# Query-side input path moved from TensorE transposes to blocked loads with VectorE 32×32 transposes, with PSUM bank choices and step order rearranged around it

A Trainium2 kernel in Tile, reviewed for correctness before it was run.

## The reference

~~~python
import numpy as np
import jax
import jax.numpy as jnp
def _softmax(x, axis=-1):
    return jax.nn.softmax(x, axis=axis)
def _gelu(x):
    return jax.nn.gelu(x, approximate=True)
def _silu(x):
    return jax.nn.silu(x)
def _sigmoid(x):
    return jax.nn.sigmoid(x)
def _layernorm(x, axis=-1, eps=1e-05):
    m = jnp.mean(x, axis=axis, keepdims=True)
    v = jnp.var(x, axis=axis, keepdims=True)
    return (x - m) / jnp.sqrt(v + eps)
def _scatter_add(tgt, idx, src, axis=0):
    return tgt.at[idx].add(src)
def _segment_sum(src, seg, n):
    return jax.ops.segment_sum(src, seg, n)
kernel_name = 'mk_xattn_seq_d1_seqx_r4_088bf2'
def setup_inputs(seed: int=0):
    np.random.seed(seed)
    _w = jnp.asarray
    def _rec_inputs():
        import jax
        import jax.numpy as jnp
        _rk = jax.random.key(seed)
        x = -0.000719 + 1.001 * jax.random.normal(jax.random.fold_in(_rk, 1), (8, 112, 320), jnp.float32)
        _lenS = 112 - jax.random.randint(jax.random.fold_in(_rk, 7), (8,), 0, max(1, 112 // 4) + 1, jnp.int32)
        _lenS2 = 375 - jax.random.randint(jax.random.fold_in(_rk, 8), (8,), 0, max(1, 375 // 4) + 1, jnp.int32)
        _ctx_2048P = jax.random.normal(jax.random.fold_in(_rk, 11), (8, 16, 512), jnp.float32)
        _ctx_2048c = jax.random.dirichlet(jax.random.fold_in(_rk, 511), 0.3 * jnp.ones((16,), jnp.float32), (8, 375))
        _ctx_2048t = jnp.einsum('bsk,bkd->bsd', _ctx_2048c, _ctx_2048P)
        _ctx_2048t = _ctx_2048t * jax.lax.rsqrt(jnp.mean(jnp.square(_ctx_2048t)) + 1e-12) * 0.953939
        ctx_2048 = 0.00257118 + 0.99863 * (_ctx_2048t + 0.3 * jax.random.normal(jax.random.fold_in(_rk, 611), (8, 375, 512), jnp.float32))
        fside_S_0 = jax.random.uniform(jax.random.fold_in(_rk, 12), (112,), jnp.float32, 0.0, 0.999706)
        return (x, ctx_2048, fside_S_0)
    x, ctx_2048, fside_S_0 = _rec_inputs()
    def _L0_xattn_setup():
        import jax, jax.numpy as jnp
        import numpy as np
        HEADS = 20
        NUM_TOKENS = 4
        IP_SCALE = 1.0
        SEM_SCALE = 0.5
        RESCALE = 1.0
        EPS = 1e-12
        def _l2norm(x, axis=-1):
            n = jnp.sqrt(jnp.sum(x * x, axis=axis, keepdims=True))
            return x / jnp.maximum(n, EPS)
        key = jax.random.key(seed)
        ks = jax.random.split(key, 10)
        B, S, C = (2, 256, 320)
        T, E = (81, 512)
        inp = {'hidden_states': jax.random.normal(ks[0], (B, S, C), jnp.float32), 'encoder_hidden_states': jax.random.normal(ks[1], (B, T, E), jnp.float32), 'spatial_mask': jax.random.uniform(ks[2], (S,), jnp.float32), 'W_q': jax.random.normal(ks[3], (C, C), jnp.float32) * C ** (-0.5), 'W_k': jax.random.normal(ks[4], (E, C), jnp.float32) * E ** (-0.5), 'W_v': jax.random.normal(ks[5], (E, C), jnp.float32) * E ** (-0.5), 'W_k_ip': jax.random.normal(ks[6], (E, C), jnp.float32) * E ** (-0.5), 'W_v_ip': jax.random.normal(ks[7], (E, C), jnp.float32) * E ** (-0.5), 'W_out': jax.random.normal(ks[8], (C, C), jnp.float32) * C ** (-0.5), 'b_out': jnp.zeros((C,), jnp.float32)}
        return inp
    _L0_xattn_all = _L0_xattn_setup()
    _L0_xattn_in = {k: v for k, v in _L0_xattn_all.items() if k in ('W_q', 'W_k', 'W_v', 'W_k_ip', 'W_v_ip', 'W_out', 'b_out')}
    del _L0_xattn_all
    return {'x': x, 'ctx_2048': ctx_2048, 'fside_S_0': fside_S_0, 'L0_xattn_W_q': _L0_xattn_in['W_q'], 'L0_xattn_W_k': _L0_xattn_in['W_k'], 'L0_xattn_W_v': _L0_xattn_in['W_v'], 'L0_xattn_W_k_ip': _L0_xattn_in['W_k_ip'], 'L0_xattn_W_v_ip': _L0_xattn_in['W_v_ip'], 'L0_xattn_W_out': _L0_xattn_in['W_out'], 'L0_xattn_b_out': _L0_xattn_in['b_out']}
def reference(x, ctx_2048, fside_S_0, L0_xattn_W_q, L0_xattn_W_k, L0_xattn_W_v, L0_xattn_W_k_ip, L0_xattn_W_v_ip, L0_xattn_W_out, L0_xattn_b_out):
    import jax
    import jax.numpy as jnp
    def _L0_xattn_ref(hidden_states, encoder_hidden_states, spatial_mask, W_q, W_k, W_v, W_k_ip, W_v_ip, W_out, b_out):
        import jax, jax.numpy as jnp
        import numpy as np
        HEADS = 20
        NUM_TOKENS = 4
        IP_SCALE = 1.0
        SEM_SCALE = 0.5
        RESCALE = 1.0
        EPS = 1e-12
        def _l2norm(x, axis=-1):
            n = jnp.sqrt(jnp.sum(x * x, axis=axis, keepdims=True))
            return x / jnp.maximum(n, EPS)
        B, S, C = hidden_states.shape
        H = HEADS
        Dh = C // H
        attn_scale = Dh ** (-0.5)
        residual = hidden_states
        text_ehs = encoder_hidden_states[:, :-NUM_TOKENS]
        ip_ehs = encoder_hidden_states[:, -NUM_TOKENS:]
        def heads(x):
            return x.reshape(B, -1, H, Dh).transpose(0, 2, 1, 3)
        q = heads(hidden_states @ W_q)
        k_t = heads(text_ehs @ W_k)
        v_t = heads(text_ehs @ W_v)
        scores_t = jnp.einsum('bhsd,bhtd->bhst', q, k_t) * attn_scale
        probs_t = jax.nn.softmax(scores_t, axis=-1)
        text_out = jnp.einsum('bhst,bhtd->bhsd', probs_t, v_t)
        text_out = text_out.transpose(0, 2, 1, 3).reshape(B, S, C)
        k_ip = heads(ip_ehs @ W_k_ip)
        v_ip = heads(ip_ehs @ W_v_ip)
        attn_scores = jnp.einsum('bhsd,bhnd->bhsn', q, k_ip) * attn_scale
        qsem = jnp.einsum('bhst,bte->bhse', probs_t, text_ehs)
        qsem = _l2norm(qsem)
        ip_n = _l2norm(ip_ehs)
        sem = jnp.einsum('bhse,bne->bhsn', qsem, ip_n)
        sem = jax.lax.stop_gradient(sem)
        fused = attn_scores + SEM_SCALE * sem
        probs_ip = jax.nn.softmax(fused, axis=-1)
        probs_ip = probs_ip * spatial_mask[None, None, :, None]
        ip_out = jnp.einsum('bhsn,bhnd->bhsd', probs_ip, v_ip)
        ip_out = ip_out.transpose(0, 2, 1, 3).reshape(B, S, C)
        out = text_out + IP_SCALE * ip_out
        out = out @ W_out + b_out
        out = out + residual
        return out / RESCALE
    x = _L0_xattn_ref(x, ctx_2048, fside_S_0, L0_xattn_W_q, L0_xattn_W_k, L0_xattn_W_v, L0_xattn_W_k_ip, L0_xattn_W_v_ip, L0_xattn_W_out, L0_xattn_b_out)
    return x
_drawn_inputs = setup_inputs
def setup_inputs(seed=0):
    import zlib
    import numpy as np
    out = dict(_drawn_inputs(seed))
    spreads = {'L0_xattn_b_out': (0.0, 0.1)}
    factors = {}
    for name, (base, spread) in spreads.items():
        noise = np.random.default_rng([zlib.crc32(name.encode()), seed]).standard_normal(out[name].shape)
        drawn = base * np.exp(spread * noise) if base else spread * noise
        out[name] = jnp.asarray(drawn.astype(out[name].dtype))
    for name, factor in factors.items():
        out[name] = (out[name] * factor).astype(out[name].dtype)
    return out
~~~

## The kernel before

This version passed the check below.

Parts that the change does not touch are left out, as marked.

~~~python
from contextlib import ExitStack
import concourse.bass as bass
import concourse.tile as tile
from concourse import mybir
from concourse.masks import make_identity
from concourse._compat import with_exitstack
F32 = mybir.dt.float32
AF = mybir.ActivationFunctionType
ALU = mybir.AluOpType
AX = mybir.AxisListType
HEADS = 20
NIP = 4
SEM_SCALE = 0.5
EPS = 1e-12
@with_exitstack
def kernel_body(
    ctx: ExitStack,
    tc: tile.TileContext,
    x: bass.AP,
    ehs: bass.AP,
    smask: bass.AP,
    w_q: bass.AP,
# ... lines 23 to 29 left out
):
    nc = tc.nc
    P = 128
    B, S, C = x.shape
    T, E = ehs.shape[1:]
    H = HEADS
    D = C // H
    TT = T - NIP
    NT = (T + P - 1) // P
    TP = NT * P
    NE = E // P
    HC = P // D
    NC = (C + P - 1) // P
    CP = NC * P
    FULL = C // P
    REST = C - FULL * P
    RG = 32
    HN = H * NIP
    VW = NIP + 1 + D
    UW = TT + VW
    UV = UW - D
    SCALE = D ** -0.5
    N = B * NIP
    LEAD = 2
    GROUP = 4
    NG = H // GROUP
    BLK = TP // RG
    QN = P // RG
    WC = [UW - c * P for c in range(NT)]
    GCOL = [sum(WC[:c]) for c in range(NT + 1)]
    GW = GCOL[NT]
    UCOL = QN * GW
    BLOCKS = [[0, 1, 2, 3], [6, 7, 4, 5], [10, 8, 11, 9]]
    PLACE = {j: (c, q) for c, js in enumerate(BLOCKS) for q, j in enumerate(js)}
    assert (H, D, NC, NT, P) == (20, 16, 3, 3, 128) and RG == 2 * D
    groups = [[i * HC + 2 * a + r for a in range(GROUP)] for i in range(2) for r in range(2)]
    groups.append([2 * HC + a for a in range(GROUP)])
    const = ctx.enter_context(tc.tile_pool(name="const", bufs=1))
    io = ctx.enter_context(tc.tile_pool(name="io", bufs=2))
    work = ctx.enter_context(tc.tile_pool(name="work", bufs=2))
    small = ctx.enter_context(tc.tile_pool(name="small", bufs=3))
    dram = ctx.enter_context(tc.tile_pool(name="dram", bufs=2, space=bass.MemoryType.DRAM))
    ps_qd = ctx.enter_context(tc.tile_pool(name="ps_qd", bufs=4, space=bass.MemoryType.PSUM))
    ps_sc = ctx.enter_context(tc.tile_pool(name="ps_sc", bufs=2, space=bass.MemoryType.PSUM))
    ps_mm = ctx.enter_context(tc.tile_pool(name="ps_mm", bufs=2, space=bass.MemoryType.PSUM))
    def bank(name, spare=False):
        if spare:
            return ps_sc.tile([P, 512], F32, tag="sc", name=name)
        return ps_mm.tile([P, 512], F32, tag="mm", name=name)
    engines = {mybir.EngineType.PE, mybir.EngineType.SP, mybir.EngineType.DVE}
    ctx.enter_context(tc.manual_schedule(engines=engines))
    prologue = ctx.enter_context(ExitStack())
    prologue.enter_context(tc.manual_schedule())
    x_sb = const.tile([S, B, C], F32, tag="x_sb", name="x_sb")
    wq_sb = const.tile([P, NC, CP], F32, tag="wq_sb", name="wq_sb")
    wk_sb = const.tile([P, NE, CP], F32, tag="wk_sb", name="wk_sb")
    wv_sb = const.tile([P, NE, C + REST], F32, tag="wv_sb", name="wv_sb")
    wkip_sb, wvip_sb = (
        work.tile([P, NIP, H, D], F32, tag="vipb", name=name).rearrange("p e h d -> p e (h d)")
        for name in ("wkip_sb", "wvip_sb")
    )
    wo_sb = const.tile([P, NC, C], F32, tag="wo_sb", name="wo_sb")
    ip_sb = const.tile([N, E], F32, tag="ip_sb", name="ip_sb")
    sm_sb = const.tile([S, 1], F32, tag="sm_sb", name="sm_sb")
    bias_sb = const.tile([S, C], F32, tag="bias_sb", name="bias_sb")
    def load_channels(eng, t, w):
        eng.dma_start(t[:, :FULL, :C], w[: FULL * P, :].rearrange("(i p) f -> p i f", p=P))
        eng.dma_start(t[:REST, FULL, :C], w[FULL * P :, :])
    def load_embed(eng, t, w):
        eng.dma_start(t[:, :, :C], w.rearrange("(p e) f -> p e f", e=NE))
    def spread(eng, t):
        v = t[:, :, FULL * P :].rearrange("p k (a r d) -> p k a r d", r=2, d=D)
        for a in (3, 2, 1):
            eng.tensor_copy(v[:, :, a, 0, :], v[:, :, a // 2, a % 2, :])
        eng.memset(v[:, :, :, 1, :], 0.0)
    def chunk(t, e):
        return t.rearrange("t (p e) -> t e p", e=NE)[:, e, :]
    def load_ctx(b):
        ct = io.tile([P, NT, E], F32, tag="ct", name=f"ct_{b}")
        if b >= LEAD:
            v = ct.rearrange("p c e -> p (c e)").rearrange("p (j f) -> p j f", f=P)
            full = TT // RG
            nc.gpsimd.memset(v[:, full, :], 0.0)
            for a in range(QN):
                nc.sync.dma_start(
                    v[a * RG : (a + 1) * RG, :full, :],
                    ehs[b, : full * RG, a * P : (a + 1) * P].rearrange("(j i) f -> i j f", i=RG),
                )
            for a in range(QN):
                nc.sync.dma_start(
                    v[a * RG : a * RG + TT - full * RG, full, :],
                    ehs[b, full * RG : TT, a * P : (a + 1) * P],
                )
            return v
        for c in range(NT):
            rows = min(P, T - c * P)
            some = rows - rows % 16
            nc.sync.dma_start(ct[:some, c, :], ehs[b, c * P : c * P + some, :])
            if some < rows:
                nc.sync.dma_start(ct[some:rows, c, :], ehs[b, c * P + some : c * P + rows, :])
        return ct
    loaded = {0: load_ctx(0)}
    nc.scalar.dma_start(ip_sb, ehs[:, TT:, :])
    wv_in = work.tile([P, BLK, P], F32, tag="xgT", name="wv_in")
    wv_in = wv_in.rearrange("p j k -> p (j k)")[:, : NE * C].rearrange("p (e f) -> p e f", f=C)
    load_embed(nc.sync, wv_in, w_v)
    nc.sync.dma_start(x_sb[:, 0, :], x[0])
    load_channels(nc.sync, wq_sb, w_q)
    load_embed(nc.sync, wk_sb, w_k)
    loaded[1] = load_ctx(1)
    ident = const.tile([P, P], F32, tag="ident", name="ident")
    make_identity(nc, ident)
    nc.gpsimd.memset(wq_sb[REST:, FULL, :], 0.0)
    half = const.tile([P, NT, P], F32, tag="half", name="half")
    nc.gpsimd.memset(half, 1.0)
    for c, js in enumerate(BLOCKS):
        for q, j in enumerate(js):
            nc.gpsimd.memset(
                half[q * RG : (q + 1) * RG, c, (j - c * QN) * RG : (j - c * QN + 1) * RG], 0.5
            )
    hmask = const.tile([P, HC], F32, tag="hmask", name="hmask")
    nc.vector.tensor_reduce(
        hmask, ident.rearrange("p (h d) -> p h d", d=D), AX.X, ALU.add
    )
    nc.vector.tensor_scalar_mul(hmask, hmask, SCALE)
    emask = const.tile([P, 2], F32, tag="emask", name="emask")
# ... lines 156 to 158 left out
    ug = const.tile([P, GCOL[NT]], F32, tag="ug", name="ug")
    for c in range(NT):
        nc.gpsimd.memset(ug[:, GCOL[c + 1] - D - 1 : GCOL[c + 1] - D], 1.0)
        nc.gpsimd.memset(ug[:, GCOL[c + 1] - D : GCOL[c + 1]], 0.0)
    NX = 2
    x_ring = []
    for i in range(NX):
        xt = const.tile([P, QN, TP], F32, tag=f"xg_{i}", name=f"xg_{i}")
        nc.gpsimd.memset(xt, 0.0)
        x_ring.append(xt)
    attn_ring = []
    for i in range(2):
        attn_ring.append(const.tile([S, CP], F32, tag=f"attn_{i}", name=f"attn_{i}"))
    k3 = const.tile([P, NT, GROUP, 2, D], F32, tag="k3", name="k3")
    def more_constants():
        nc.gpsimd.memset(k3[:, :, :, 1, :], 0.0)
        nc.gpsimd.memset(wo_sb[REST:, FULL, :], 0.0)
        for at in attn_ring:
            nc.gpsimd.memset(at[:, C:], 0.0)
    ipT = const.tile([P, NE, N], F32, tag="ipT", name="ipT")
    ipnT = const.tile([P, NE, N], F32, tag="ipnT", name="ipnT")
    kip = const.tile([P, NC, N], F32, tag="kip", name="kip")
    kipb = const.tile([P, NC, HC, NIP], F32, tag="kipb", name="kipb")
    vipd = dram.tile([N, C], F32, tag="vipd", name="vipd", bufs=1)
    vipx = dram.tile([2, H, NIP, C], F32, tag="vipx", name="vipx", bufs=1)
# ... lines 184 to 194 left out
    def normalised_prompts():
        sq = work.tile([N, E], F32, tag="ipn", name="ipsq", bufs=1)
        ss = small.tile([N, 1], F32, tag="ipss", name="ipss", bufs=1)
# ... lines 198 to 202 left out
        rn = small.tile([N, 1], F32, tag="iprn", name="iprn", bufs=1)
        nc.scalar.activation(rn, ss, AF.Sqrt)
        nc.vector.reciprocal(rn, rn)
        ipn = work.tile([N, E], F32, tag="ipn", name="ipn", bufs=1)
        nc.vector.tensor_scalar(ipn, ip_sb, rn, 0.5, op0=ALU.mult, op1=ALU.mult)
        yield
        for src, dst, n in ((ipn, ipnT, "n"), (ip_sb, ipT, "r")):
            ps = bank(f"ps_ipT{n}")
            for e in range(NE):
                nc.tensor.transpose(
                    ps[:, e * N : (e + 1) * N], chunk(src, e), ident[:N, :N]
                )
            nc.vector.tensor_copy(
# ... lines 216 to 218 left out
    def prompt_projections():
        both = work.tile([2 * N, CP], F32, tag="ipkv", name="ipkv", bufs=1)
        kp = both[:N]
        last = kp[:, FULL * P :].rearrange("n (a r d) -> n a r d", r=2, d=D)
        nc.gpsimd.memset(last[:, :, 1, :], 0.0)
        ps = bank("ps_ipkv")
        for e in range(NE):
            for i, w in enumerate((wkip_sb, wvip_sb)):
                nc.tensor.matmul(
                    ps[i * N : (i + 1) * N, :C],
                    ipT[:, e, :],
# ... lines 230 to 232 left out
                )
        nc.scalar.copy(kp[:, : FULL * P], ps[:N, : FULL * P])
        nc.scalar.copy(
            last[:, :, 0, :], ps[:N, FULL * P : C].rearrange("n (a d) -> n a d", d=D)
        )
        nc.scalar.copy(both[N : 2 * N, :C], ps[N : 2 * N, :C])
        yield
        ps = bank("ps_kip")
        for i in range(NC):
            nc.tensor.transpose(
                ps[:, i * N : (i + 1) * N], kp[:, i * P : (i + 1) * P], ident[:N, :N]
            )
        nc.scalar.copy(kip, ps[:, : NC * N].rearrange("p (i n) -> p i n", n=N))
        for i in range(NC):
            nc.vector.tensor_tensor(
                kipb[:, i],
# ... lines 249 to 252 left out
        yield
        nc.sync.dma_start(vipd, both[N : 2 * N, :C])
        yield
    queries = {}
    pairs = [[0]] + [list(range(b, min(b + 2, B))) for b in range(1, B, 2)]
    def project_queries(bs):
        n = len(bs)
        end = bs[0] == B - 1
        xT = work.tile([P, NC, 2 * S], F32, tag="xT", name=f"xT_{bs[0]}", bufs=1)
        qm = work.tile([P, NC, 2, 2 * S], F32, tag="qm", name=f"qm_{bs[0]}", bufs=2)
        qT = const.tile([P, NC, S], F32, tag="qT", name="qT") if bs[0] == 0 else None
        for j, b in enumerate(bs):
            queries[b] = (qT, qm, j)
        nc.gpsimd.memset(xT[REST:, FULL, :], 0.0)
        for i in range(NC):
            cn = min(P, C - i * P)
            if bs[0] == 0:
                ps = ps_qd.tile([P, 512], F32, tag="qd", name=f"ps_x_0_{i}")
            else:
                ps = bank(f"ps_x_{bs[0]}_{i}", spare=i > 0)
            for j, b in enumerate(bs):
                nc.tensor.transpose(
                    ps[:cn, j * S : (j + 1) * S], x_sb[:, b, i * P : i * P + cn], ident[:S, :S]
                )
            nc.scalar.copy(xT[:cn, i, : n * S], ps[:cn, : n * S])
            yield
        for i in range(NC):
            if end and i == FULL:
                ps = ps_qd.tile([P, 512], F32, tag="qd", name=f"ps_q_{bs[0]}_{i}")
            else:
                ps = bank(f"ps_q_{bs[0]}_{i}")
            for j in range(NC):
                nc.tensor.matmul(
                    ps[:, : n * S],
                    wq_sb[:, j, i * P : (i + 1) * P],
                    xT[:, j, : n * S],
                    start=(j == 0),
                    stop=(j == NC - 1),
                )
            for r in range(2 if i < FULL else 1):
                nc.vector.tensor_scalar_mul(
                    qm[:, i, r, : n * S], ps[:, : n * S], emask[:, r : r + 1]
                )
            if qT is not None:
                nc.scalar.copy(qT[:, i, :], ps[:, :S])
            yield
    st = {}
# ... lines 300 to 302 left out
    def begin(b):
        s = st[b] = dict(ct=loaded.pop(b))
        s["ctxT"] = work.tile([P, NE, TP], F32, tag="ctxT", name=f"ctxT_{b}")
        if b < LEAD:
            nc.gpsimd.memset(s["ctxT"][:, :, T:], 0.0)
        s["kT"] = work.tile([P, NC, T], F32, tag="kT", name=f"kT_{b}")
        s["k3"] = k3
        s["vd"] = dram.tile([TP, C], F32, tag="vd", name=f"vd_{b}")
        s["u"] = work.tile([P, UCOL], F32, tag="u", name=f"u_{b}")
        s["vr"] = work.tile([P, BLK, NG, D], F32, tag="vr", name=f"vr_{b}")
        s["ipl"] = work.tile([S, H, NIP], F32, tag="ipl", name=f"ipl_{b}")
        s["ss"] = work.tile([S, H], F32, tag="ss", name=f"ss_{b}")
        s["pvs"] = work.tile([S, H, VW], F32, tag="pvs", name=f"pvs_{b}")
# ... lines 316 to 325 left out
    def transposed_context(b):
# ... lines 327 to 329 left out
        if b >= LEAD:
            for c in range(NT):
                some = slice(c * QN, (c + 1) * QN)
                nc.vector.transpose(
                    ctxT[:, :, c * P : (c + 1) * P].rearrange("p e (j i) -> p j e i", i=RG),
                    ct[:, some, :].rearrange("p j (k e) -> p j e k", e=NE),
                )
                yield
            return
        for c in range(NT):
            rows = min(P, TT - c * P)
            if b > 0 and c < 2:
                ps = ps_qd.tile([P, 512], F32, tag="qd", name=f"ps_c_{b}_{c}")
# ... lines 343 to 368 left out
    def first_gram():
        ctxT = st[0]["ctxT"]
        banks = []
        for c in range(NT):
            banks.append(ps_qd.tile([P, 512], F32, tag="qd", name=f"ps_g_0_{c}"))
# ... lines 374 to 388 left out
    def doubled(ps, c, mask):
        t0 = c * P
        k = min(P, TT - t0)
        g = ug[:, GCOL[c] : GCOL[c] + T - t0]
        nc.scalar.mul(g, ps, 2.0)
        nc.gpsimd.tensor_tensor(g[:, :k], g[:, :k], mask[:, :k], ALU.mult)
    def gram_banks(b):
        st["ps_g", b] = ps = [bank(f"ps_g_{b}_{c}") for c in range(2)]
        for n, t in enumerate(ps):
            cleared(t, n + 1)
    def gram(b):
        ctxT = st[b]["ctxT"]
        nc.gpsimd.tensor_copy(ctxT[:, :, TT:T], ipnT[:, :, b * NIP : (b + 1) * NIP])
        ps = st.pop(("ps_g", b))
        ps.append(ps[1][:, 2 * P :])
        todo = []
        for q in range(QN):
            begun = 0
            for c in range(NT):
                for e in range(NE):
                    todo.append((begun, c, q, e))
                    begun += T - BLOCKS[c][q] * RG
        todo.sort()
        first = max(n for n, (_, c, _, _) in enumerate(todo) if c == 0)
        for n, (_, c, q, e) in enumerate(todo):
            j = BLOCKS[c][q]
            nc.tensor.matmul(
                ps[c][q * RG : (q + 1) * RG, j * RG - c * P : T - c * P],
                ctxT[:, e, j * RG : (j + 1) * RG],
                ctxT[:, e, j * RG : T],
                start=(e == 0),
                stop=(e == NE - 1),
            )
            if n == first:
                doubled(ps[0][:, :T], 0, half[:, 0])
                yield
        for c in range(1, NT):
            doubled(ps[c][:, : T - c * P], c, half[:, c])
            yield
    def gram_to_groups(b, blocks, eng=nc.sync):
        for q in blocks:
            for a in range(GROUP):
                eng.dma_start(
                    st[b]["u"][a * RG : (a + 1) * RG, q * GW : (q + 1) * GW],
                    ug[q * RG : (q + 1) * RG, :],
                )
    def keys(b):
        s = st[b]
        if b > 0:
            nc.gpsimd.tensor_copy(s["kT"][:, :, TT:], kip[:, :, b * NIP : (b + 1) * NIP])
        for i in range(NC):
            ps = bank(f"ps_k_{b}_{i}", spare=0 < b < B - 1 and i == FULL)
            if 0 < b < B - 1 and i == FULL:
                for c in range(NT):
                    rows = min(P, TT - c * P)
                    nc.tensor.transpose(
                        ps[:, c * P : c * P + rows],
                        s["k3"][:rows, c].rearrange("p a r d -> p (a r d)"),
                        ident[:rows, :rows],
                    )
                nc.scalar.copy(s["kT"][:, i, :TT], ps[:, :TT])
                yield
                return
            for e in range(NE):
                nc.tensor.matmul(
                    ps[:, :TT],
                    wk_sb[:, e, i * P : (i + 1) * P],
# ... lines 456 to 458 left out
                )
            nc.scalar.copy(s["kT"][:, i, :TT], ps[:, :TT])
            yield
    def last_keys(b, ps):
        s = st[b]
        for e in range(NE):
            if e == NE // 2:
                yield
            nc.tensor.matmul(
                ps[:, :TT],
                wk_sb[:, e, FULL * P :],
# ... lines 470 to 472 left out
            )
        nc.scalar.copy(s["kT"][:, FULL, :TT], ps[:, :TT])
        yield
    def values(b):
        s = st[b]
        s["vext"] = work.tile([P, NT, C + REST], F32, tag="vext", name=f"vext_{b}", bufs=1)
        ctxT, vext = s["ctxT"], s["vext"]
        w = C + REST if 0 < b < B - 1 else C
        for c in range(NT):
            ps = bank(f"ps_v_{b}_{c}")
            for e in range(NE):
                nc.tensor.matmul(
                    ps[:, :w],
                    ctxT[:, e, c * P : (c + 1) * P],
# ... lines 487 to 489 left out
                )
            nc.scalar.copy(vext[:, c, :w], ps[:, :w])
            if w > C and c == NT - 1:
                nc.gpsimd.tensor_copy(
                    s["k3"][:, :, :, 0, :],
                    vext[:, :, C:].rearrange("p c (a d) -> p c a d", d=D),
                )
            yield
    def values_to_dram(b, eng, c0=0, c1=NT):
        eng.dma_start(
            st[b]["vd"][c0 * P : c1 * P].rearrange("(c p) x -> p c x", p=P),
# ... lines 501 to 510 left out
    def prompt_values(b):
        st[b]["vip"] = work.tile([P, NIP, H, D], F32, tag="vipb", name=f"vip_{b}")[:S]
# ... lines 513 to 524 left out
    def load_prompt_values_by_head():
        t = io.tile([P, NT, E], F32, tag="ct", name="bd")
# ... lines 527 to 543 left out
    def placed(b, g, chunks=range(NT)):
        s = st[b]
        for c in chunks:
# ... lines 547 to 549 left out
            nc.gpsimd.tensor_copy(v, dealt(b, c, s["vr"][:, c * QN : (c + 1) * QN, g, :]))
    def prompt_logits(b):
        s = st[b]
        qT = queries[b][0]
# ... lines 554 to 566 left out
    def scores(b, g, a, early=False, ps=None):
# ... lines 568 to 570 left out
        if early and (g + a // 2) % 2:
            ps = ps_qd.tile([P, 512], F32, tag="qd", name=f"ps_s_{b}_{g}_{a}")
        elif ps is None:
            ps = ps_sc.tile([P, 512], F32, tag="sc", name=f"ps_s_{b}_{g}_{a}")
# ... lines 575 to 583 left out
    def home(b, g):
        if b == B - 1 and g == 1:
            t = io.tile([P, NT, E], F32, tag="ct", name=f"p_{b}_{g}").rearrange("p c e -> p (c e)")
        elif b == B - 1 and g == 3:
            t = wv_sb.rearrange("p e f -> p (e f)")
        else:
            return work.tile([S, GROUP, TT], F32, tag="p", name=f"p_{b}_{g}", bufs=3)
        return t[:S, : GROUP * TT].rearrange("p (a t) -> p a t", t=TT)
    def probabilities(b, g, a, hold=False):
        s = st[b]
        ps = s.pop(("sc", g, a))
        nmx = small.tile([S, 1], F32, tag="nmx", name=f"nmx_{b}_{g}_{a}", bufs=4)
# ... lines 596 to 606 left out
    def transposed(b, g):
        xg = x_ring[(b * NG + g) % NX]
        xT = work.tile([P, BLK, P], F32, tag="xgT", name=f"xgT_{b}_{g}")
# ... lines 610 to 616 left out
    def multiplied(b, g):
# ... lines 618 to 620 left out
        for a in range(GROUP):
            if b == B - 1 and g % 2:
                banks.append(bank(f"ps_qd_{b}_{g}_{a}", spare=a > 1))
            else:
                banks.append(ps_qd.tile([P, 512], F32, tag="qd", name=f"ps_qd_{b}_{g}_{a}"))
# ... lines 626 to 641 left out
    def shared(b, g, n):
        s = st[b]
        some = list(enumerate(zip(groups[g], s["qd", g])))[:n]
        if b == B - 1:
            t = work.tile([P, NE, TP], F32, tag="ctxT", name=f"shared_{b}_{g}")
            prods = [t[:S, a, :TT] for a, _ in some]
        else:
            t = work.tile([S, NIP, H, D], F32, tag="wv", name=f"shared_{b}_{g}", bufs=1)
# ... lines 650 to 663 left out
    def reduced(b, g, a0=0, a1=GROUP):
        s = st[b]
        for a, (h, ps) in list(enumerate(zip(groups[g], s["qd", g])))[a0:a1]:
            junk = small.tile([S, TT], F32, tag="junk", name=f"junk_{b}_{h}", bufs=1)
# ... lines 668 to 681 left out
    def finish(b, heads=(0, H), bd=None):
# ... lines 683 to 687 left out
        def sm(name):
            return small.tile([S, H], F32, tag=name, name=f"{name}_{b}_{h0}", bufs=1)[:, :n]
        def sm4(name):
            return small.tile([S, H, NIP], F32, tag=name, name=f"{name}_{b}_{h0}", bufs=1)[:, :n]
# ... lines 692 to 694 left out
        if "xb" not in s:
            s["xb"] = work.tile([S, C], F32, tag="xb", name=f"xb_{b}", bufs=1)
# ... lines 697 to 738 left out
        if bd is not None:
# ... lines 740 to 743 left out
            wT = work.tile([P, NE, TP], F32, tag="ctxT", name=f"wT_{b}")[:, 0, :S]
            if n < H:
                nc.gpsimd.memset(wT[n * NIP : HN], 0.0)
            nc.scalar.copy(wT[: n * NIP], ps[: n * NIP, :S])
            yield
            ps = bank(f"ps_a_{b}_{h0}")
            if b == B - 2:
                warm(ps, 3)
            for i in range(i0, i1):
                o = ps[:, i * S : (i + 1) * S]
                nc.tensor.matmul(
                    o, attn[:, i * P : (i + 1) * P], ident[:S, :S], start=True, stop=False
                )
                nc.tensor.matmul(
                    o,
                    bd[:HN, i * P : (i + 1) * P],
                    wT[:HN],
                    start=False,
                    stop=True,
                )
            yield
            aT = work.tile([P, NC, S], F32, tag="aT", name=f"aT_{b}_{h0}")
            nc.scalar.copy(
                aT[:, i0:i1], ps[:, i0 * S : i1 * S].rearrange("p (i s) -> p i s", s=S)
            )
            yield
            s["o"] = bank(f"ps_o_{b}", spare=True)
            for i in range(i0, i1):
                nc.tensor.matmul(
                    s["o"][:S, :C], aT[:, i, :], wo_sb[:, i, :], start=(i == 0), stop=(i == NC - 1)
                )
            if h1 < H:
                yield
                return
            yield
        else:
            yield from prompt_sums_and_projection(b, s, eng, part, n, h0, i0, i1, w, attn, ah)
        ob = work.tile([S, C], F32, tag="ob", name=f"ob_{b}", bufs=1)
        nc.vector.tensor_tensor(ob, s["o"][:S, :C], s["xb"], ALU.add)
        yield
        nc.sync.dma_start(out[b], ob)
        del st[b]
        yield
    def prompt_sums_and_projection(b, s, eng, part, n, h0, i0, i1, w, attn, ah):
        wv = work.tile([S, NIP, H, D], F32, tag="wv", name=f"wv_{b}_{h0}", bufs=1)[:, :, :n]
        eng.tensor_tensor(
            wv,
            s["vip"][:, :, part],
            w.rearrange("p h n -> p n h").unsqueeze(3).to_broadcast([S, NIP, n, D]),
            ALU.mult,
        )
        eng.tensor_tensor(wv[:, :2], wv[:, :2], wv[:, 2:], ALU.add)
        eng.tensor_tensor(ah, ah, wv[:, 0], ALU.add)
        eng.tensor_tensor(ah, ah, wv[:, 1], ALU.add)
        yield
        ps = bank(f"ps_a_{b}_{h0}", spare=True)
        for i in range(i0, i1):
            nc.tensor.transpose(
                ps[:, i * S : (i + 1) * S], attn[:, i * P : (i + 1) * P], ident[:S, :S]
            )
        aT = work.tile([P, NC, S], F32, tag="aT", name=f"aT_{b}_{h0}")
        nc.scalar.copy(
            aT[:, i0:i1], ps[:, i0 * S : i1 * S].rearrange("p (i s) -> p i s", s=S)
        )
        yield
        s["o"] = bank(f"ps_o_{b}")
        ps = s["o"]
        for i in range(i0, i1):
            nc.tensor.matmul(
                ps[:S, :C], aT[:, i, :], wo_sb[:, i, :], start=(i == 0), stop=(i == NC - 1)
            )
        yield
    def projected_prompts(bd):
        k0 = FULL * HC * NIP
        k = HN - k0
        ps = bank("ps_bT", spare=True)
        nc.tensor.matmul(
            ps[:REST, :k],
            bd[k0:HN, FULL * P : C],
            ident[k0:HN, k0:HN],
            start=True,
            stop=True,
        )
        bT = work.tile([P, NC, S], F32, tag="aT", name="bT")
        nc.scalar.copy(bT[:REST, 0, :k], ps[:REST, :k])
        yield
        ps = bank("ps_bw", spare=True)
        nc.tensor.matmul(
            ps[:k, :C], bT[:REST, 0, :k], wo_sb[:REST, FULL, :], start=True, stop=True
        )
        bw = work.tile([S, NIP, H, D], F32, tag="wv", name="bw", bufs=1)
        bw = bw.rearrange("p n h d -> p n (h d)")[:k, 0, :]
        nc.scalar.copy(bw, ps[:k, :C])
        st[B - 1]["bw"] = bw
        yield
    def last_heads(b):
        s = st[b]
        h0, n = FULL * HC, GROUP
        part = slice(h0, H)
        def sm(name, *shape):
            return small.tile([S, n, *shape], F32, tag=f"{name}l", name=f"{name}_last", bufs=1)
# ... lines 845 to 873 left out
        aT = work.tile([P, NC, S], F32, tag="aT", name=f"aT_{b}_{h0}")
        nc.scalar.copy(aT[:, FULL, :], ps[:, :S])
        nc.vector.tensor_reduce(sx, ex, AX.X, ALU.add)
        nc.vector.reciprocal(rx, sx)
        nc.vector.scalar_tensor_tensor(w, ex, sm_sb, over_ip(rx), ALU.mult, ALU.mult)
        yield
        k = n * NIP
        ps = bank(f"ps_wT_{b}_{h0}")
        nc.tensor.transpose(ps[:k, :S], w.rearrange("s h n -> s (h n)"), ident[:S, :S])
        wT = small.tile([S, S], F32, tag="wTl", name="wT_last", bufs=1)
        nc.scalar.copy(wT[:k], ps[:k, :S])
        yield
        nc.tensor.matmul(
            s["o"][:S, :C], aT[:, FULL, :], wo_sb[:, FULL, :], start=False, stop=False
        )
        nc.tensor.matmul(s["o"][:S, :C], wT[:k], s["bw"], start=False, stop=True)
        yield
        ob = work.tile([S, C], F32, tag="xb", name=f"ob_{b}", bufs=1)
        nc.vector.tensor_tensor(ob, s["o"][:S, :C], s["xb"], ALU.add)
        nc.sync.dma_start(out[b], ob)
        del st[b]
        yield
# ... lines 896 to 906 left out
    def between(b, g):
        nb = b + 1
        new = nb < B
        first = [bs for bs in pairs if bs[0] == (nb if b == 0 else nb + 1)]
        rest = [bs for bs in pairs if bs[0] == nb]
        if g == 0:
            if new:
                run(("g", nb), lambda: gram(nb), 2)
            if new:
                run(("g", nb), None)
            if b == 0:
                run(("v", nb), None)
            if b > 0 and new:
                run(("f", b - 1), lambda: finish(b - 1))
        if g == 1:
            if new:
                run(("v", nb), lambda: values(nb), 1 if b == 0 else 2)
            if b == 0:
                run(("pp",), prompt_projections)
            for bs in first if b == 0 else ():
                run(("q", bs[0]), lambda: project_queries(bs), 3)
        if g == 2 and new:
            run(("v", nb), None)
            run(("k", nb), lambda: keys(nb))
            for bs in first if b == 0 else ():
                run(("q", bs[0]), None)
        if g == 2 and b > 0 and new:
            run(("f", b - 1), None, 2)
        if g == 3:
            if new:
                run(("k", nb), None, 1)
            if b > 0 and new:
                run(("f", b - 1), None)
            for bs in first if b > 0 else ():
                run(("q", bs[0]), lambda: project_queries(bs), 3)
            if b == 0:
                run(("t", b), lambda: prompt_logits(b))
            for bs in rest:
                run(("q", bs[0]), None)
        if g < NT and nb + 1 < B:
            run(("c", nb + 1), lambda: transposed_context(nb + 1))
        if g == 4:
            if b > 0 and new:
                run(("f", b - 1), None, 2)
            if nb < B - 1:
                run(("k", nb), None, 1)
            for bs in (first if b > 0 else []) + (rest if b < B - 2 else []):
                run(("q", bs[0]), None)
    prompts = normalised_prompts()
    context = transposed_context(0)
    products = first_gram()
    next(prompts)
    awake(4)
    next(context)
    awake(3)
    next(context)
    next(products)
    next(prompts)
    next(context)
    order_values()
    drain(products)
    nc.scalar.preload_act_table(AF.Exp)
    gram_to_groups(0, range(QN - 1))
    run(("v", 0), lambda: values(0))
    run(("q", 0), lambda: project_queries(pairs[0]), 3)
    gram_to_groups(0, (QN - 1,), nc.scalar)
    run(("v", 0), None, 2)
    values_to_dram(0, nc.scalar)
    values_to_groups(0)
    spread(nc.gpsimd, wq_sb)
    nc.gpsimd.tensor_copy(wv_sb[:, :, C:], wk_sb[:, :, FULL * P : C])
    spread(nc.gpsimd, wk_sb)
    run(("q", 0), None)
    run(("k", 0), lambda: keys(0))
    run(("q", 0), None)
    for a in range(GROUP):
        scores(0, 0, a, early=True)
        probabilities(0, 0, a)
    drain(transposed_context(1))
    run(("q", 0), None)
    run(("k", 0), None)
    for a in range(GROUP):
        scores(0, 1, a, early=True)
        probabilities(0, 1, a)
    load_embed(nc.sync, wkip_sb, w_k_ip)
    load_embed(nc.sync, wvip_sb, w_v_ip)
    placed(0, 0)
    transposed(0, 0)
    load_next(2)
    run(("k", 0), None)
    run(("v", 1), lambda: values(1))
    more_constants()
    prologue.close()
    def load_x(b0, b1):
        nc.sync.dma_start(x_sb[:, b0:b1, :], x[b0:b1].rearrange("b s c -> s b c"))
    def load_rest(n):
        if n == 0:
            load_x(1, 3)
        elif n == 2:
            load_channels(nc.sync, wo_sb, w_out)
        elif n == 3:
            nc.sync.dma_start(sm_sb, smask.unsqueeze(1))
            nc.sync.dma_start(bias_sb, b_out.partition_broadcast(S))
        elif n == NG:
            load_x(3, 5)
        elif n == 2 * NG:
            load_x(5, B)
    def ahead(n):
        c, d = steps[n + LEAD : n + LEAD + 2]
        if steps[n] == (B - 2, NG - 2):
            todo = ((c, 2, 3), (c, 0, 1), (d, 2, 3))
        elif steps[n] == (B - 2, NG - 1):
            todo = ((c, 0, 1), (d, 2, 3), (d, 0, 1))
        else:
            todo = ((c, 2, 3), (c,), (c, 0, 1))
        return [[(t[0], a) for a in t[1:]] for t in todo]
    ctx.enter_context(tc.manual_schedule(engines=engines | {mybir.EngineType.Activation}))
    for n, (b, g) in enumerate(steps[:-NG]):
        now, more, then = ahead(n)
        for j, _ in enumerate(multiplied(b, g)):
            if j == 0:
                for c, a in now:
                    scores(*c, a)
                    probabilities(*c, a)
                for c, a in more:
                    scores(*c, a, ps=bank(f"ps_s_{c[0]}_{c[1]}_{a}"))
                    probabilities(*c, a, hold=True)
            if j == 6:
                for c, a in then:
                    scores(*c, a)
            if j == 2:
                if g == 0:
# ... lines 1039 to 1042 left out
                if 1 <= g <= 3:
                    gram_to_groups(b + 1, {1: (0,), 2: (2,), 3: (3,)}[g])
                if g in (1, 2) and b > 0:
                    run(("f", b - 1), None)
        value_sums(b, g)
        if g == 2 and b > 0:
            run(("f", b - 1), None)
        for c, a in then:
            probabilities(*c, a)
        if n == len(steps) - NG - 1:
            sums = shared(b, g, GROUP // 2)
            next(sums)
            reduced(b, g, 2)
        else:
            reduced(b, g)
        placed(*steps[n + 1])
        if g == 0 and b > 1:
            run(("f", b - 2), None)
        load_rest(n)
# ... lines 1062 to 1065 left out
        elif g == 3:
            values_to_groups(b + 1)
        if g in (2, 3) and b == 0:
            run(("pp",), None)
        if (b, g) == (B - 3, 1):
            prompt_values_by_head()
        if (b, g) == (B - 2, 1):
            bd = load_prompt_values_by_head()
        if g == NG - 1 and b < B - 2:
            prompt_values(b)
        between(b, g)
        if g == 1:
            values_to_dram(b + 1, nc.sync, 0, 2)
        if g == 2:
            values_to_dram(b + 1, nc.sync, 2)
    ctx.enter_context(
        tc.manual_schedule(
# ... lines 1083 to 1091 left out
    for g in range(NG):
# ... lines 1093 to 1099 left out
        for j, _ in enumerate(multiplied(b, g)):
# ... lines 1101 to 1108 left out
            if g == 1 and j in (2, 3):
                for a in ((3, 2), (1, 0))[j - 2]:
                    ps = ps_qd.tile([P, 512], F32, tag="qd", name=f"ps_s_{b}_{NG - 1}_{a}")
# ... lines 1112 to 1168 left out
_INS = [
# ... lines 1170 to 1180 left out
_OUTS = [((8, 112, 320), "float32")]
def kernel(**inputs):
# ... lines 1183 to 1189 left out
    for name in _INS:
        a = _np.ascontiguousarray(inputs[name])
        arrays[f"in_{name}_dram"] = a
        args.append(
            nc.dram_tensor(
# ... lines 1195 to 1197 left out
    for i, (shape, dtype) in enumerate(_OUTS):
        dt = _mybir.dt.from_np(_np.dtype(dtype))
        args.append(nc.dram_tensor(f"out_{i}_dram", shape, dt, kind="ExternalOutput").ap())
# ... lines 1201 to 1206 left out
~~~

## The change

The change takes the transposes of `x` off TensorE and frees the PSUM banks and ScalarE copies they needed. `x` is loaded in 32-row blocks into a two-slot buffer `xr_sb`, and one VectorE 32×32 transpose per batch element puts channels on partitions. `W_q` is loaded with its rows in the same permuted order, so the projection contracts matching channels. The freed time is used to issue the first scores of each step before its main products, and some transposes and projections move to other banks and steps.

~~~diff
--- before.py
+++ after.py
@@ -80,9 +80,12 @@
     ctx.enter_context(tc.manual_schedule(engines=engines))
     prologue = ctx.enter_context(ExitStack())
     prologue.enter_context(tc.manual_schedule())
     x_sb = const.tile([S, B, C], F32, tag="x_sb", name="x_sb")
+    xr_sb = const.tile([P, 2, QN, NC * RG], F32, tag="xr_sb", name="xr_sb")
+    nc.vector.memset(xr_sb[:, 0], 0.0)
     wq_sb = const.tile([P, NC, CP], F32, tag="wq_sb", name="wq_sb")
+    nc.vector.memset(wq_sb[:, FULL, :], 0.0)
     wk_sb = const.tile([P, NE, CP], F32, tag="wk_sb", name="wk_sb")
     wv_sb = const.tile([P, NE, C + REST], F32, tag="wv_sb", name="wv_sb")
     wkip_sb, wvip_sb = (
         work.tile([P, NIP, H, D], F32, tag="vipb", name=name).rearrange("p e h d -> p e (h d)")
@@ -91,8 +94,24 @@
     wo_sb = const.tile([P, NC, C], F32, tag="wo_sb", name="wo_sb")
     ip_sb = const.tile([N, E], F32, tag="ip_sb", name="ip_sb")
     sm_sb = const.tile([S, 1], F32, tag="sm_sb", name="sm_sb")
     bias_sb = const.tile([S, C], F32, tag="bias_sb", name="bias_sb")
+    XB = C // QN
+    XR = XB - 2 * RG
+    def load_blocks(eng, t, w):
+        for a in range(QN):
+            eng.dma_start(
+                t[a * RG : (a + 1) * RG, :2, :C],
+                w[a * XB : a * XB + 2 * RG, :].rearrange("(e k) f -> k e f", k=RG),
+            )
+        for a in range(QN):
+            eng.dma_start(t[a * RG : a * RG + XR, 2, :C], w[a * XB + 2 * RG : (a + 1) * XB, :])
+    def load_x_blocks(b, j):
+        for a in range(QN):
+            nc.sync.dma_start(
+                xr_sb[a * RG : a * RG + S // QN, j, :, :XB],
+                x[b, :, a * XB : (a + 1) * XB].rearrange("(q i) f -> i q f", q=QN),
+            )
     def load_channels(eng, t, w):
         eng.dma_start(t[:, :FULL, :C], w[: FULL * P, :].rearrange("(i p) f -> p i f", p=P))
         eng.dma_start(t[:REST, FULL, :C], w[FULL * P :, :])
     def load_embed(eng, t, w):
@@ -132,15 +151,15 @@
     nc.scalar.dma_start(ip_sb, ehs[:, TT:, :])
     wv_in = work.tile([P, BLK, P], F32, tag="xgT", name="wv_in")
     wv_in = wv_in.rearrange("p j k -> p (j k)")[:, : NE * C].rearrange("p (e f) -> p e f", f=C)
     load_embed(nc.sync, wv_in, w_v)
-    nc.sync.dma_start(x_sb[:, 0, :], x[0])
-    load_channels(nc.sync, wq_sb, w_q)
+    load_x_blocks(0, 0)
+    load_blocks(nc.sync, wq_sb, w_q)
     load_embed(nc.sync, wk_sb, w_k)
     loaded[1] = load_ctx(1)
     ident = const.tile([P, P], F32, tag="ident", name="ident")
     make_identity(nc, ident)
-    nc.gpsimd.memset(wq_sb[REST:, FULL, :], 0.0)
+    nc.gpsimd.memset(xr_sb[:, 1], 0.0)
     half = const.tile([P, NT, P], F32, tag="half", name="half")
     nc.gpsimd.memset(half, 1.0)
     for c, js in enumerate(BLOCKS):
         for q, j in enumerate(js):
@@ -257,25 +276,17 @@
     pairs = [[0]] + [list(range(b, min(b + 2, B))) for b in range(1, B, 2)]
     def project_queries(bs):
         n = len(bs)
         end = bs[0] == B - 1
-        xT = work.tile([P, NC, 2 * S], F32, tag="xT", name=f"xT_{bs[0]}", bufs=1)
+        xT = work.tile([P, NC, 2, QN, RG], F32, tag="xT", name=f"xT_{bs[0]}", bufs=1)
         qm = work.tile([P, NC, 2, 2 * S], F32, tag="qm", name=f"qm_{bs[0]}", bufs=2)
         qT = const.tile([P, NC, S], F32, tag="qT", name="qT") if bs[0] == 0 else None
         for j, b in enumerate(bs):
             queries[b] = (qT, qm, j)
-        nc.gpsimd.memset(xT[REST:, FULL, :], 0.0)
-        for i in range(NC):
-            cn = min(P, C - i * P)
-            if bs[0] == 0:
-                ps = ps_qd.tile([P, 512], F32, tag="qd", name=f"ps_x_0_{i}")
-            else:
-                ps = bank(f"ps_x_{bs[0]}_{i}", spare=i > 0)
-            for j, b in enumerate(bs):
-                nc.tensor.transpose(
-                    ps[:cn, j * S : (j + 1) * S], x_sb[:, b, i * P : i * P + cn], ident[:S, :S]
-                )
-            nc.scalar.copy(xT[:cn, i, : n * S], ps[:cn, : n * S])
+            nc.vector.transpose(
+                xT[:, :, j].rearrange("p e q i -> p q e i"),
+                xr_sb[:, j].rearrange("p q (e k) -> p q e k", k=RG),
+            )
             yield
         for i in range(NC):
             if end and i == FULL:
                 ps = ps_qd.tile([P, 512], F32, tag="qd", name=f"ps_q_{bs[0]}_{i}")
@@ -284,9 +295,9 @@
             for j in range(NC):
                 nc.tensor.matmul(
                     ps[:, : n * S],
                     wq_sb[:, j, i * P : (i + 1) * P],
-                    xT[:, j, : n * S],
+                    xT[:, j, :n, :, : S // QN],
                     start=(j == 0),
                     stop=(j == NC - 1),
                 )
             for r in range(2 if i < FULL else 1):
@@ -436,9 +447,9 @@
         s = st[b]
         if b > 0:
             nc.gpsimd.tensor_copy(s["kT"][:, :, TT:], kip[:, :, b * NIP : (b + 1) * NIP])
         for i in range(NC):
-            ps = bank(f"ps_k_{b}_{i}", spare=0 < b < B - 1 and i == FULL)
+            ps = bank(f"ps_k_{b}_{i}", spare=1 < b < B - 1 and i == FULL)
             if 0 < b < B - 1 and i == FULL:
                 for c in range(NT):
                     rows = min(P, TT - c * P)
                     nc.tensor.transpose(
@@ -795,9 +806,9 @@
         eng.tensor_tensor(wv[:, :2], wv[:, :2], wv[:, 2:], ALU.add)
         eng.tensor_tensor(ah, ah, wv[:, 0], ALU.add)
         eng.tensor_tensor(ah, ah, wv[:, 1], ALU.add)
         yield
-        ps = bank(f"ps_a_{b}_{h0}", spare=True)
+        ps = bank(f"ps_a_{b}_{h0}")
         for i in range(i0, i1):
             nc.tensor.transpose(
                 ps[:, i * S : (i + 1) * S], attn[:, i * P : (i + 1) * P], ident[:S, :S]
             )
@@ -922,13 +933,11 @@
             if new:
                 run(("v", nb), lambda: values(nb), 1 if b == 0 else 2)
             if b == 0:
                 run(("pp",), prompt_projections)
-            for bs in first if b == 0 else ():
-                run(("q", bs[0]), lambda: project_queries(bs), 3)
         if g == 2 and new:
+            run(("k", nb), lambda: keys(nb))
             run(("v", nb), None)
-            run(("k", nb), lambda: keys(nb))
             for bs in first if b == 0 else ():
                 run(("q", bs[0]), None)
         if g == 2 and b > 0 and new:
             run(("f", b - 1), None, 2)
@@ -936,23 +945,24 @@
             if new:
                 run(("k", nb), None, 1)
             if b > 0 and new:
                 run(("f", b - 1), None)
-            for bs in first if b > 0 else ():
-                run(("q", bs[0]), lambda: project_queries(bs), 3)
-            if b == 0:
-                run(("t", b), lambda: prompt_logits(b))
             for bs in rest:
                 run(("q", bs[0]), None)
         if g < NT and nb + 1 < B:
             run(("c", nb + 1), lambda: transposed_context(nb + 1))
+        for bs in first:
+            if g in ((0, 1) if b == 0 else (2, 3)[: len(bs)]):
+                run(("q", bs[0]), lambda: project_queries(bs))
         if g == 4:
             if b > 0 and new:
                 run(("f", b - 1), None, 2)
             if nb < B - 1:
                 run(("k", nb), None, 1)
             for bs in (first if b > 0 else []) + (rest if b < B - 2 else []):
                 run(("q", bs[0]), None)
+            if b == 0:
+                run(("t", b), lambda: prompt_logits(b))
     prompts = normalised_prompts()
     context = transposed_context(0)
     products = first_gram()
     next(prompts)
@@ -963,13 +973,13 @@
     next(products)
     next(prompts)
     next(context)
     order_values()
+    run(("q", 0), lambda: project_queries(pairs[0]))
     drain(products)
     nc.scalar.preload_act_table(AF.Exp)
     gram_to_groups(0, range(QN - 1))
     run(("v", 0), lambda: values(0))
-    run(("q", 0), lambda: project_queries(pairs[0]), 3)
     gram_to_groups(0, (QN - 1,), nc.scalar)
     run(("v", 0), None, 2)
     values_to_dram(0, nc.scalar)
     values_to_groups(0)
@@ -981,14 +991,16 @@
     run(("q", 0), None)
     for a in range(GROUP):
         scores(0, 0, a, early=True)
         probabilities(0, 0, a)
+    load_x_blocks(1, 0)
     drain(transposed_context(1))
     run(("q", 0), None)
     run(("k", 0), None)
     for a in range(GROUP):
         scores(0, 1, a, early=True)
         probabilities(0, 1, a)
+    load_x_blocks(2, 1)
     load_embed(nc.sync, wkip_sb, w_k_ip)
     load_embed(nc.sync, wvip_sb, w_v_ip)
     placed(0, 0)
     transposed(0, 0)
@@ -999,10 +1011,12 @@
     prologue.close()
     def load_x(b0, b1):
         nc.sync.dma_start(x_sb[:, b0:b1, :], x[b0:b1].rearrange("b s c -> s b c"))
     def load_rest(n):
+        if g in (0, 2) and b + 2 in (3, 5, 7) and b + 2 + g // 2 < B:
+            load_x_blocks(b + 2 + g // 2, g // 2)
         if n == 0:
-            load_x(1, 3)
+            load_x(0, 3)
         elif n == 2:
             load_channels(nc.sync, wo_sb, w_out)
         elif n == 3:
             nc.sync.dma_start(sm_sb, smask.unsqueeze(1))
@@ -1022,13 +1036,13 @@
         return [[(t[0], a) for a in t[1:]] for t in todo]
     ctx.enter_context(tc.manual_schedule(engines=engines | {mybir.EngineType.Activation}))
     for n, (b, g) in enumerate(steps[:-NG]):
         now, more, then = ahead(n)
+        for c, a in now:
+            scores(*c, a)
+            probabilities(*c, a)
         for j, _ in enumerate(multiplied(b, g)):
             if j == 0:
-                for c, a in now:
-                    scores(*c, a)
-                    probabilities(*c, a)
                 for c, a in more:
                     scores(*c, a, ps=bank(f"ps_s_{c[0]}_{c[1]}_{a}"))
                     probabilities(*c, a, hold=True)
             if j == 6:
~~~

## The check

The check is the build for the chip, then a run in the instruction-level simulator with its race detector on. The run must end, and the outputs must be finite and agree with the reference within bounds. The ways it can end:

A. it passes
B. a data race: two accesses to the same memory (SBUF, PSUM or DRAM) that nothing orders, a PSUM bank conflict among them
C. a semaphore race: a wait that different increments can meet, or an increment or clear that is not ordered with a wait and can change what the wait sees
D. deadlock or hang: instructions wait on each other for ever, whether the build finds the cycle, the simulator stops, or the run times out
E. NaN or inf turns up in an output or on the way
F. wrong values: finite, but they differ from the reference by more than the check allows
G. a read of memory that was never written or still holds another tile's data, or an access out of bounds
H. the build refuses the kernel: no space, an operand or instruction that the hardware rules do not allow, or a check of the builder such as low-precision accumulation
I. the chip stops the program with an error

## The review, before the run

**Layout.** XB = 80, XR = 16, S // QN = 28.
- `load_x_blocks` puts x[b, 28q+i, 80a+f] at `xr_sb[32a+i, j, q, f]`.
- The block transpose gives `xT[32a+k, e, j, q, i]` = x[b, 28q+i, 80a+32e+k].
- `load_blocks` puts row 80a+32e+k of `w_q` at `wq_sb[32a+k, e]`, and rows 80a+64..80a+79 at chunk 2, k < 16. Both operands use the same permutation.
- The moving operand `xT[:, j, :n, :, : S // QN]` streams (n, q, i), which is column j·112+s of `ps`. `qm` and `qT` keep their old order.

**Uninitialised reads.**
- `xr_sb[:, 0]` and `xr_sb[:, 1]` are zeroed whole before any load. Loads touch only 28 of 32 rows and 80 of 96 columns, so the padding stays zero through every reuse.
- Chunk 2 of `wq_sb` is cleared on all 128 partitions before its loads. Chunks 0 and 1 are loaded on all 128. `spread` reads columns 256..319 and fills the rest.
- For n = 1 only `xT[:, :, 0]` is written, and `:n` reads only that.

**Generator counts.** `project_queries` now yields n+3 times.
- Pair [0]: one run after `order_values()`, then three.
- Pair [1,2]: transposes at (0,0) and (0,1); projections at (0,2), (0,3), (0,4).
- Pair [3,4]: transposes at (1,2) and (1,3); projections at (1,4), (2,3), (2,4). [5,6] repeats this two batches later.
- Pair [7]: transpose at (5,2), projections at (5,4) and (6,3). The old count also left one for the tail.
- Scores of (1,0) are issued at step (0,3), after projection 0. Scores of (1,4) are issued at (1,2), after projection 2.

**`xr_sb` reuse.** Slot 0 takes b = 0, 1, 3, 5, 7 and slot 1 takes 2, 4, 6. Each load follows the previous transpose in code order and precedes its own: b=3 loads at (1,0), b=4 at (1,2), and they are read in `between(1,2)` and `between(1,3)`. Tile orders both directions. `load_rest` sees the loop's `b` and `g` as closure variables, which are current when it is called.

**`xT`, `qm`.** `xT` has one buffer. Its last reader, for example at (0,4), precedes the next first write at (1,2). `qm` has two buffers and the older pair is finished.

**PSUM slots.**
- `ps_a` moves to `mm`, is copied out before its yield, and `ps_o` comes after it. The ten `finish` runs appear to put `ps_a` in `between(b,3)`. The gram banks hold both `mm` slots only inside g = 0, and `ps_a` cannot fall there because `ps_o`, the addition and the store all come later.
- `keys(1)` closes its `mm` bank within its chunk.
- The moved `now` scores start with both `sc` slots free, since the earlier `then` probabilities have read theirs. The three `p` buffers suffice: p of step n−1 is released by `reduced` before step n.

**Other reordering.** Keys before values is harmless: only the FULL chunk needs `k3`, and it runs at g = 4. `prompt_logits(0)` at (0,4) still precedes `finish(0)`. `x_sb[:, 0]` is loaded at n = 0, before `finish(0)` needs it.

**SBUF.** Growth is 3072 bytes for `xr_sb` plus 384 for `xT`. My tally of visible tiles after the change is about 211,000 bytes per partition. The Trainium skill's SBUF page leaves roughly 208 KiB, or 212,992, after the descriptor scratch. About 2 KB remains for any tile in lines not shown.

**Operand shapes.** The transpose is [128,4,3,32] on both sides, like the existing context transpose. The moving operand [P,n,4,28] against a flat output has equal element counts and few enough dimensions. A builder that insists on equal shapes would refuse it.

**Numerics.** This is the same fp32 sum in another order.

Least trust: SBUF headroom, then the multi-dimensional matmul operand.

A 0.77, B 0.02, C 0.01, D 0.05, E 0.01, F 0.03, G 0.02, H 0.08, I 0.01

Forecast: A.

## The result

The version passed the check. It also gave the right result on a Trainium2 chip.

## Which parts matter

Each of these was run through the same check:

- the change without its part at lines 142 to 277 (from `nc.gpsimd.memset(wq_sb[REST:, FULL, :], 0.0)`) of the kernel before: was refused by the build ("IndexError: too many indices for AP: access pattern is 3-dimensional, but 5 were indexed /   line 1224, in kernel: kernel_body(tc, *args) /   line 1005, in kernel_body: run(("q", 0), None)")
- the change without its part at lines 288 to 799 (from `xT[:, j, : n * S],`) of the kernel before: was refused by the build ("IndexError: slice (None, Some(112), None) for dimension 2 is out of range [0, 2] for [128, 3, 2, 4, 32] /   line 1216, in kernel: kernel_body(tc, *args) /   line 989, in kernel_body: run(("q", 0), None)")

## Why

**Channel order.** The Trainium skill's VectorE page says the VectorE transpose works on 32×32 blocks only, so with these loads of 80 adjacent columns per 32-partition group the channels do not land in natural order. The code permutes both operands alike.
- `x[b, :, a * XB : (a + 1) * XB]` with XB = 80 and the block transpose put channel 80a+32e+k at partition 32a+k of chunk e of `xT`.
- `load_blocks` puts the same row of `w_q` at partition 32a+k of chunk e. Two full chunks and 16 rows of the third, over four values of a, cover 320 channels once each.
- Keeping `load_channels` for `wq_sb` would have paired wrong channels and given finite wrong values (not run).

**Padding.** In chunk 2, partitions 32a+16 to 32a+31 hold no channel.
- For weights they are covered by `nc.vector.memset(wq_sb[:, FULL, :], 0.0)`, placed before the loads. The old memset of `wq_sb[REST:, FULL, :]` stood after the loads. Kept there, it would have missed partitions 16–31 and 48–63 and wiped loaded rows at 64–79 and 96–111. The first run above puts that line back but stopped earlier, so this is not shown.
- For `x`, each slot of `xr_sb` is zeroed whole before its first load. Loads write 28 of 32 rows and 80 of 96 columns, so the padding stays zero through every reuse.

**The moving operand.** `xT[:, j, :n, :, : S // QN]` skips the 4 padding rows per block. It streams n·4·28 = n·112 columns in row order, which is the width of `ps[:, : n * S]`. Both runs with a part left out failed here. The old three-dimensional `xT` with the new index gave "too many indices for AP", and the new `xT` with `xT[:, j, : n * S]` gave "slice (None, Some(112), None) for dimension 2 is out of range". They show only that the tile's shape and its reader must change together.

**Reuse of `xr_sb`.** Slot 0 takes batches 0, 1, 3, 5, 7 and slot 1 takes 2, 4, 6. In code order each load follows the previous transpose of its slot and precedes its own. Batch 4 is loaded by `load_rest` at step (1,2), while its transpose is in `between(1, 3)`. Tile makes the semaphores for both directions. A load placed after its transpose would have transposed what the slot held before, giving finite wrong values (not run).

**The residual.** The opening load of `x_sb[:, 0, :]` is gone, and `load_x(0, 3)` now supplies it. Leaving `load_x(1, 3)` would have left batch 0 of `x_sb` unwritten for any later reader (not run).

**Generator counts.** `project_queries` yields n + 3 times.
- Pair [1, 2] is run at g = 0, 1, 2, 3, 4 of b = 0, which is five.
- Pair [3, 4] is run at (1,2), (1,3), (1,4), (2,3), (2,4), also five.
- Scores of (1,0) are issued at step (0,3), after the first projection in `between(0, 2)`. One run fewer there would have put the read of `qm` before its write.

**PSUM slots.** The `now` scores move ahead of `multiplied`, and they use the two `sc` slots. Query transposes no longer take any bank, and `ps_a` in `prompt_sums_and_projection` moves to `mm`. `keys` for later batches still takes an `sc` slot, but `nc.scalar.copy(s["kT"][:, i, :TT], ps[:, :TT])` empties it before the yield.

**Not settled.** No run isolates the bank moves, the order of keys and values, or the early scores. It is open whether any of them was needed to avoid a deadlock. How much SBUF is left is not shown, only that it fits.

## On a chip

The chip run gave the right result, which settles the values for that run but shows nothing about whether the change is faster. The Trainium skill's PSUM page says that two engines on the same bank and quadrant at once are neither arbitrated nor stalled by the hardware, so the kernel still rests on the semaphores Tile generates, and one right run does not measure their margin.

## The review in hindsight

The forecast was right. What decided it was working out both layouts to one formula, "x[b, 28q+i, 80a+32e+k]" against row 80a+32e+k of `w_q`, then checking that the padding is zeroed before the loads and stays zero. The count of n + 3 yields against the printed `run` calls closed the question of scores reading `qm` too early.

The review named the multi-dimensional matmul operand as a place of little trust. The build accepted it, and both runs with a part left out stopped at that operand's indexing.

One step was thin. "The moved `now` scores start with both `sc` slots free, since the earlier `then` probabilities have read theirs" leaves out another user of that tag. `keys` takes an `sc` bank for its last chunk when 1 < b < B - 1, in `between` at g = 4, just before a step begins. The conclusion holds because the ScalarE copy of that bank stands before the yield, but that line should have been quoted. The tally of SBUF also leaned on tiles that could not all be seen, as the review said.

## What to carry to other kernels

When a transpose moves to VectorE's 32×32 blocks, write the resulting index as a formula and check that the other matmul operand is loaded in the same permutation. List which padding rows and columns the new layout leaves, and see that they are zeroed before the loads, since a memset right for the old layout can miss some rows and wipe others. Change every reader of a reshaped tile with it, and recount a generator's yields against its resumptions when its stages change.
